# Moving the split of packed edge ids from the edge-matrix block to the tail of layer 0's Pool work, with its scratch re-placed

A Trainium2 kernel in raw Bass, reviewed for correctness before it was run.

## The reference

~~~python
import numpy as np
import jax
import jax.numpy as jnp
def _softmax(x, axis=-1):
    return jax.nn.softmax(x, axis=axis)
def _gelu(x):
    return jax.nn.gelu(x, approximate=True)
def _silu(x):
    return jax.nn.silu(x)
def _sigmoid(x):
    return jax.nn.sigmoid(x)
def _layernorm(x, axis=-1, eps=1e-05):
    m = jnp.mean(x, axis=axis, keepdims=True)
    v = jnp.var(x, axis=axis, keepdims=True)
    return (x - m) / jnp.sqrt(v + eps)
def _scatter_add(tgt, idx, src, axis=0):
    return tgt.at[idx].add(src)
def _segment_sum(src, seg, n):
    return jax.ops.segment_sum(src, seg, n)
kernel_name = 'mk_gnn_resnorm_d4_gnn_r8_581206'
def setup_inputs(seed: int=0):
    np.random.seed(seed)
    _w = jnp.asarray
    def _rec_inputs():
        import jax
        import jax.numpy as jnp
        _gk = jax.random.key(seed)
        x = -0.0002117 + 1 * jax.random.normal(jax.random.fold_in(_gk, 1), (1250, 512), jnp.float32)
        src = jax.random.randint(jax.random.fold_in(_gk, 2), (40000,), 0, 1250, jnp.int32)
        dst = jnp.minimum((1250 * jax.random.uniform(jax.random.fold_in(_gk, 3), (40000,)) ** 2.0).astype(jnp.int32), 9999)
        _o = jnp.argsort(dst, stable=True)
        src = src[_o]
        dst = dst[_o]
        edge_attr_128 = -5.16925e-05 + 1.00005 * jax.random.normal(jax.random.fold_in(_gk, 11), (40000, 128), jnp.float32)
        edge_weight = jax.random.uniform(jax.random.fold_in(_gk, 13), (40000,), jnp.float32, 0.0, 0.999996)
        return (x, src, dst, edge_attr_128, edge_weight)
    x, src, dst, edge_attr_128, edge_weight = _rec_inputs()
    def _L0_gnn_setup():
        import jax, jax.numpy as jnp
        import numpy as np
        N = 6250
        IN_CH = 512
        OUT_CH = 512
        DEG = 32
        E = N * DEG
        key = jax.random.key(seed)
        kx, kwc, kwn, kb, ke = jax.random.split(key, 5)
        x = jax.random.normal(kx, (N, IN_CH), dtype=jnp.float32)
        bound = 1.0 / np.sqrt(IN_CH)
        wc = jax.random.uniform(kwc, (IN_CH, OUT_CH), minval=-bound, maxval=bound, dtype=jnp.float32)
        wn = jax.random.uniform(kwn, (IN_CH, OUT_CH), minval=-bound, maxval=bound, dtype=jnp.float32)
        bias = jax.random.uniform(kb, (OUT_CH,), minval=-bound, maxval=bound, dtype=jnp.float32)
        src = jnp.repeat(jnp.arange(N, dtype=jnp.int64), DEG)
        dst = jax.random.randint(ke, (E,), 0, N, dtype=jnp.int64)
        edge_index = jnp.stack([src, dst], axis=0)
        return {'x': x, 'wc': wc, 'wn': wn, 'bias': bias, 'edge_index': edge_index}
    _L0_gnn_all = _L0_gnn_setup()
    _L0_gnn_in = {k: v for k, v in _L0_gnn_all.items() if k in ('wc', 'wn', 'bias')}
    del _L0_gnn_all
    def _L1_gnn_setup():
        import jax, jax.numpy as jnp
        import numpy as np
        D = 512
        H = 8
        DH = D // H
        F = 256
        L = 2
        N = 2500
        E = 40000
        EPS = 1e-05
        def _xavier(key, shape):
            fan_out, fan_in = (shape[-2], shape[-1])
            lim = float(np.sqrt(6.0 / (fan_in + fan_out)))
            return jax.random.uniform(key, shape, jnp.float32, -lim, lim)
        def _batchnorm(x, g, b):
            mu = jnp.mean(x, axis=0)
            var = jnp.mean(jnp.square(x - mu), axis=0)
            return (x - mu) * jax.lax.rsqrt(var + EPS) * g + b
        def _layernorm(x, g, b):
            mu = jnp.mean(x, axis=-1, keepdims=True)
            var = jnp.mean(jnp.square(x - mu), axis=-1, keepdims=True)
            return (x - mu) * jax.lax.rsqrt(var + EPS) * g + b
        key = jax.random.key(seed)
        ks = jax.random.split(key, 12)
        src = jax.random.normal(ks[0], (N, D), jnp.float32)
        edge_index = jax.random.randint(ks[1], (2, E), 0, N)
        return {'src': src, 'edge_index': edge_index, 'Wq': _xavier(ks[2], (L, D, D)), 'bq': jnp.zeros((L, D), jnp.float32), 'Wk': _xavier(ks[3], (L, D, D)), 'Wv': _xavier(ks[4], (L, D, D)), 'Wo': _xavier(ks[5], (L, D, D)), 'bo': jnp.zeros((L, D), jnp.float32), 'W1': _xavier(ks[6], (L, F, D)), 'b1': jnp.zeros((L, F), jnp.float32), 'W2': _xavier(ks[7], (L, D, F)), 'b2': jnp.zeros((L, D), jnp.float32), 'g1': jnp.ones((L, D), jnp.float32), 'beta1': jnp.zeros((L, D), jnp.float32), 'g2': jnp.ones((L, D), jnp.float32), 'beta2': jnp.zeros((L, D), jnp.float32), 'ln_g': jnp.ones((D,), jnp.float32), 'ln_b': jnp.zeros((D,), jnp.float32)}
    _L1_gnn_all = _L1_gnn_setup()
    _L1_gnn_in = {k: v for k, v in _L1_gnn_all.items() if k in ('Wq', 'bq', 'Wk', 'Wv', 'Wo', 'bo', 'W1', 'b1', 'W2', 'b2', 'g1', 'beta1', 'g2', 'beta2', 'ln_g', 'ln_b')}
    del _L1_gnn_all
    def _L2_gnn_setup():
        import jax, jax.numpy as jnp
        import numpy as np
        N = 1250
        E = 20000
        D_IN = 512
        D_OUT = 512
        key = jax.random.key(seed)
        k1, k2, k3, k4, k5 = jax.random.split(key, 5)
        x = jax.random.normal(k1, (N, D_IN), dtype=jnp.float32)
        edge_index = jax.random.randint(k2, (2, E), 0, N, dtype=jnp.int64)
        edge_attr = jax.random.uniform(k3, (E,), dtype=jnp.float32)
        W = jax.random.normal(k4, (D_IN, D_OUT), dtype=jnp.float32) * 0.05
        b = jax.random.normal(k5, (D_OUT,), dtype=jnp.float32) * 0.05
        return {'x': x, 'edge_index': edge_index, 'edge_attr': edge_attr, 'W': W, 'b': b}
    _L2_gnn_all = _L2_gnn_setup()
    _L2_gnn_in = {k: v for k, v in _L2_gnn_all.items() if k in ('W', 'b')}
    del _L2_gnn_all
    def _L3_gnn_setup():
        import jax, jax.numpy as jnp
        import numpy as np
        LN_EPS = 1e-05
        def layer_norm(x, g, b):
            m = jnp.mean(x, axis=-1, keepdims=True)
            v = jnp.mean(jnp.square(x - m), axis=-1, keepdims=True)
            return (x - m) * jax.lax.rsqrt(v + LN_EPS) * g + b
        key = jax.random.key(seed)
        ks = jax.random.split(key, 16)
        N, E, D, ED = (6250, 100000, 512, 128)
        s = lambda k, shape, fan: (jax.random.normal(k, shape, jnp.float32) * (1.0 / np.sqrt(fan))).astype(jnp.float32)
        return {'node_feats': jax.random.normal(ks[0], (N, D), jnp.float32), 'edge_index': jax.random.randint(ks[1], (2, E), 0, N, jnp.int64), 'edge_attr': jax.random.normal(ks[2], (E, ED), jnp.float32), 'W_edge': s(ks[3], (ED, D), ED), 'b_edge': jnp.zeros((D,), jnp.float32), 'eps': jnp.zeros((), jnp.float32), 'W1': s(ks[4], (D, 2 * D), D), 'b1': jnp.zeros((2 * D,), jnp.float32), 'g1': jnp.ones((2 * D,), jnp.float32), 'be1': jnp.zeros((2 * D,), jnp.float32), 'W2': s(ks[5], (2 * D, D), 2 * D), 'b2': jnp.zeros((D,), jnp.float32), 'g2': jnp.ones((D,), jnp.float32), 'be2': jnp.zeros((D,), jnp.float32), 'gA': jnp.ones((D,), jnp.float32), 'bA': jnp.zeros((D,), jnp.float32), 'M1': s(ks[6], (D, 2 * D), D), 'M2': s(ks[7], (2 * D, D), 2 * D), 'gB': jnp.ones((D,), jnp.float32), 'bB': jnp.zeros((D,), jnp.float32)}
    _L3_gnn_all = _L3_gnn_setup()
    _L3_gnn_in = {k: v for k, v in _L3_gnn_all.items() if k in ('W_edge', 'b_edge', 'eps', 'W1', 'b1', 'g1', 'be1', 'W2', 'b2', 'g2', 'be2', 'gA', 'bA', 'M1', 'M2', 'gB', 'bB')}
    del _L3_gnn_all
    return {'x': x, 'src': src, 'dst': dst, 'edge_attr_128': edge_attr_128, 'edge_weight': edge_weight, 'L0_gnn_wc': _L0_gnn_in['wc'], 'L0_gnn_wn': _L0_gnn_in['wn'], 'L0_gnn_bias': _L0_gnn_in['bias'], 'L1_gnn_Wq': _L1_gnn_in['Wq'], 'L1_gnn_bq': _L1_gnn_in['bq'], 'L1_gnn_Wk': _L1_gnn_in['Wk'], 'L1_gnn_Wv': _L1_gnn_in['Wv'], 'L1_gnn_Wo': _L1_gnn_in['Wo'], 'L1_gnn_bo': _L1_gnn_in['bo'], 'L1_gnn_W1': _L1_gnn_in['W1'], 'L1_gnn_b1': _L1_gnn_in['b1'], 'L1_gnn_W2': _L1_gnn_in['W2'], 'L1_gnn_b2': _L1_gnn_in['b2'], 'L1_gnn_g1': _L1_gnn_in['g1'], 'L1_gnn_beta1': _L1_gnn_in['beta1'], 'L1_gnn_g2': _L1_gnn_in['g2'], 'L1_gnn_beta2': _L1_gnn_in['beta2'], 'L1_gnn_ln_g': _L1_gnn_in['ln_g'], 'L1_gnn_ln_b': _L1_gnn_in['ln_b'], 'L2_gnn_W': _L2_gnn_in['W'], 'L2_gnn_b': _L2_gnn_in['b'], 'L3_gnn_W_edge': _L3_gnn_in['W_edge'], 'L3_gnn_b_edge': _L3_gnn_in['b_edge'], 'L3_gnn_eps': _L3_gnn_in['eps'], 'L3_gnn_W1': _L3_gnn_in['W1'], 'L3_gnn_b1': _L3_gnn_in['b1'], 'L3_gnn_g1': _L3_gnn_in['g1'], 'L3_gnn_be1': _L3_gnn_in['be1'], 'L3_gnn_W2': _L3_gnn_in['W2'], 'L3_gnn_b2': _L3_gnn_in['b2'], 'L3_gnn_g2': _L3_gnn_in['g2'], 'L3_gnn_be2': _L3_gnn_in['be2'], 'L3_gnn_gA': _L3_gnn_in['gA'], 'L3_gnn_bA': _L3_gnn_in['bA'], 'L3_gnn_M1': _L3_gnn_in['M1'], 'L3_gnn_M2': _L3_gnn_in['M2'], 'L3_gnn_gB': _L3_gnn_in['gB'], 'L3_gnn_bB': _L3_gnn_in['bB']}
def reference(x, src, dst, edge_attr_128, edge_weight, L0_gnn_wc, L0_gnn_wn, L0_gnn_bias, L1_gnn_Wq, L1_gnn_bq, L1_gnn_Wk, L1_gnn_Wv, L1_gnn_Wo, L1_gnn_bo, L1_gnn_W1, L1_gnn_b1, L1_gnn_W2, L1_gnn_b2, L1_gnn_g1, L1_gnn_beta1, L1_gnn_g2, L1_gnn_beta2, L1_gnn_ln_g, L1_gnn_ln_b, L2_gnn_W, L2_gnn_b, L3_gnn_W_edge, L3_gnn_b_edge, L3_gnn_eps, L3_gnn_W1, L3_gnn_b1, L3_gnn_g1, L3_gnn_be1, L3_gnn_W2, L3_gnn_b2, L3_gnn_g2, L3_gnn_be2, L3_gnn_gA, L3_gnn_bA, L3_gnn_M1, L3_gnn_M2, L3_gnn_gB, L3_gnn_bB):
    import jax
    import jax.numpy as jnp
    def _L0_gnn_ref(x, wc, wn, bias, edge_index):
        import jax, jax.numpy as jnp
        import numpy as np
        N = 6250
        IN_CH = 512
        OUT_CH = 512
        DEG = 32
        E = N * DEG
        alpha = x @ wc
        beta = x @ wn
        src, dst = (edge_index[0], edge_index[1])
        sums = jax.ops.segment_sum(beta[dst], src, num_segments=x.shape[0])
        counts = jax.ops.segment_sum(jnp.ones_like(src, dtype=beta.dtype), src, num_segments=x.shape[0])
        gamma = sums / counts[:, None]
        return alpha + gamma + bias
    def _L1_gnn_ref(src, edge_index, Wq, bq, Wk, Wv, Wo, bo, W1, b1, W2, b2, g1, beta1, g2, beta2, ln_g, ln_b):
        import jax, jax.numpy as jnp
        import numpy as np
        D = 512
        H = 8
        DH = D // H
        F = 256
        L = 2
        N = 2500
        E = 40000
        EPS = 1e-05
        def _xavier(key, shape):
            fan_out, fan_in = (shape[-2], shape[-1])
            lim = float(np.sqrt(6.0 / (fan_in + fan_out)))
            return jax.random.uniform(key, shape, jnp.float32, -lim, lim)
        def _batchnorm(x, g, b):
            mu = jnp.mean(x, axis=0)
            var = jnp.mean(jnp.square(x - mu), axis=0)
            return (x - mu) * jax.lax.rsqrt(var + EPS) * g + b
        def _layernorm(x, g, b):
            mu = jnp.mean(x, axis=-1, keepdims=True)
            var = jnp.mean(jnp.square(x - mu), axis=-1, keepdims=True)
            return (x - mu) * jax.lax.rsqrt(var + EPS) * g + b
        n = src.shape[0]
        scaling = float(DH) ** (-0.5)
        tgt = edge_index[1]
        srcidx = edge_index[0]
        x = src
        for l in range(L):
            q = ((x @ Wq[l].T + bq[l]) * scaling).reshape(n, H, DH)
            k = (x @ Wk[l].T).reshape(n, H, DH)
            v = (x @ Wv[l].T).reshape(n, H, DH)
            scores = jnp.einsum('ehd,ehd->eh', q[tgt], k[srcidx])
            m = jax.ops.segment_max(scores, tgt, num_segments=n)
            p = jnp.exp(scores - m[tgt])
            s = jax.ops.segment_sum(p, tgt, num_segments=n)
            w = p / (s[tgt] + 1e-16)
            agg = jax.ops.segment_sum(w[:, :, None] * v[srcidx], tgt, num_segments=n)
            attn = agg.reshape(n, D) @ Wo[l].T + bo[l]
            x = _batchnorm(x + attn, g1[l], beta1[l])
            ff = jax.nn.relu(x @ W1[l].T + b1[l]) @ W2[l].T + b2[l]
            x = _batchnorm(x + ff, g2[l], beta2[l])
        return _layernorm(x, ln_g, ln_b)
    def _L2_gnn_ref(x, edge_index, edge_attr, W, b):
        import jax, jax.numpy as jnp
        import numpy as np
        N = 1250
        E = 20000
        D_IN = 512
        D_OUT = 512
        n = x.shape[0]
        row, col = (edge_index[0], edge_index[1])
        loop = jnp.arange(n, dtype=edge_index.dtype)
        row_f = jnp.concatenate([row, loop])
        col_f = jnp.concatenate([col, loop])
        ew = jnp.concatenate([edge_attr, jnp.ones((n,), dtype=edge_attr.dtype)])
        deg = jax.ops.segment_sum(ew, col_f, num_segments=n)
        dinv = jnp.where(deg > 0, jax.lax.rsqrt(deg), 0.0)
        norm = dinv[row_f] * ew * dinv[col_f]
        h = x @ W
        msg = h[row_f] * norm[:, None]
        out = jax.ops.segment_sum(msg, col_f, num_segments=n)
        return out + b
    def _L3_gnn_ref(node_feats, edge_index, edge_attr, W_edge, b_edge, eps, W1, b1, g1, be1, W2, b2, g2, be2, gA, bA, M1, M2, gB, bB):
        import jax, jax.numpy as jnp
        import numpy as np
        LN_EPS = 1e-05
        def layer_norm(x, g, b):
            m = jnp.mean(x, axis=-1, keepdims=True)
            v = jnp.mean(jnp.square(x - m), axis=-1, keepdims=True)
            return (x - m) * jax.lax.rsqrt(v + LN_EPS) * g + b
        N = node_feats.shape[0]
        src, dst = (edge_index[0], edge_index[1])
        edge_emb = edge_attr @ W_edge + b_edge
        msg = jax.nn.relu(node_feats[src] + edge_emb)
        aggr = jax.ops.segment_sum(msg, dst, num_segments=N)
        h = (1.0 + eps) * node_feats + aggr
        h = jax.nn.gelu(layer_norm(h @ W1 + b1, g1, be1), approximate=False)
        h = jax.nn.gelu(layer_norm(h @ W2 + b2, g2, be2), approximate=False)
        h = layer_norm(node_feats + h, gA, bA)
        m = jax.nn.gelu(h @ M1, approximate=False) @ M2
        return layer_norm(h + m, gB, bB)
    edge_index = jnp.stack([src, dst])
    x = _layernorm(x + _L0_gnn_ref(x, L0_gnn_wc, L0_gnn_wn, L0_gnn_bias, edge_index), axis=-1)
    x = _layernorm(x + _L1_gnn_ref(x, edge_index, L1_gnn_Wq, L1_gnn_bq, L1_gnn_Wk, L1_gnn_Wv, L1_gnn_Wo, L1_gnn_bo, L1_gnn_W1, L1_gnn_b1, L1_gnn_W2, L1_gnn_b2, L1_gnn_g1, L1_gnn_beta1, L1_gnn_g2, L1_gnn_beta2, L1_gnn_ln_g, L1_gnn_ln_b), axis=-1)
    x = _layernorm(x + _L2_gnn_ref(x, edge_index, edge_weight, L2_gnn_W, L2_gnn_b), axis=-1)
    x = _layernorm(x + _L3_gnn_ref(x, edge_index, edge_attr_128, L3_gnn_W_edge, L3_gnn_b_edge, L3_gnn_eps, L3_gnn_W1, L3_gnn_b1, L3_gnn_g1, L3_gnn_be1, L3_gnn_W2, L3_gnn_b2, L3_gnn_g2, L3_gnn_be2, L3_gnn_gA, L3_gnn_bA, L3_gnn_M1, L3_gnn_M2, L3_gnn_gB, L3_gnn_bB), axis=-1)
    return x
_drawn_inputs = setup_inputs
def setup_inputs(seed=0):
    import zlib
    import numpy as np
    out = dict(_drawn_inputs(seed))
    spreads = {'L1_gnn_bq': (0.0, 0.344),
     'L1_gnn_bo': (0.0, 2.0),
     'L1_gnn_b1': (0.0, 0.276),
     'L1_gnn_b2': (0.0, 2.0),
     'L1_gnn_g1': (1.0, 0.2),
     'L1_gnn_beta1': (0.0, 0.1),
     'L1_gnn_g2': (1.0, 0.2),
     'L1_gnn_beta2': (0.0, 0.1),
     'L1_gnn_ln_g': (1.0, 0.2),
     'L1_gnn_ln_b': (0.0, 0.1),
     'L3_gnn_b_edge': (0.0, 0.275),
     'L3_gnn_b1': (0.0, 2.0),
     'L3_gnn_g1': (1.0, 0.2),
     'L3_gnn_be1': (0.0, 0.1),
     'L3_gnn_b2': (0.0, 0.1),
     'L3_gnn_g2': (1.0, 0.2),
     'L3_gnn_be2': (0.0, 0.1),
     'L3_gnn_gA': (1.0, 0.2),
     'L3_gnn_bA': (0.0, 0.1),
     'L3_gnn_gB': (1.0, 0.2),
     'L3_gnn_bB': (0.0, 0.1)}
    factors = {'L0_gnn_bias': 3.191}
    for name, (base, spread) in spreads.items():
        noise = np.random.default_rng([zlib.crc32(name.encode()), seed]).standard_normal(out[name].shape)
        drawn = base * np.exp(spread * noise) if base else spread * noise
        out[name] = jnp.asarray(drawn.astype(out[name].dtype))
    for name, factor in factors.items():
        out[name] = (out[name] * factor).astype(out[name].dtype)
    return out
~~~

## The kernel before

This version passed the check below.

Parts that the change does not touch are left out, as marked.

~~~python
import collections
import concourse.bass as bass
from concourse import mybir
F32 = mybir.dt.float32
F32R = mybir.dt.float32r
F16 = mybir.dt.float16
BF16 = mybir.dt.bfloat16
I32 = mybir.dt.int32
U32 = mybir.dt.uint32
U16 = mybir.dt.uint16
ALU = mybir.AluOpType
ACT = mybir.ActivationFunctionType
AX = mybir.AxisListType.X
P = 128
N = 1250
D = 512
E = 40000
NB = -(-N // P)
NP = NB * P
KC = D // P
EC = 320
EP = E // EC
assert EP * EC == E and EP <= P
GT = 4
GE = GT * P
REC = 4
C3 = 417
W3 = 3 * C3
WIDE = (0, C3, 2 * C3)
NK3 = 3 * NB
NG = (E + NB * (GE - 1)) // GE
NT = NG * GT
NPAIR = NG + 2 * NB
NTX = NT + GT
assert NT <= 512 and NG % 4 == 0
H = 8
DH = D // H
HP = H // 2
FF = 256
LAYERS = 2
ED = 128
D2 = 2 * D
EPS = 1e-5
BATCHES = ((0, 4), (4, 8), (8, NB))
ARENA, ARENA_END = 16512, 229344
NEVER = -2.0 ** 100
BOUND = 2.0 ** 64
class Steps:
    def __init__(self, nc, eng, sem):
        self.sem, self.eng, self.n = nc.alloc_semaphore(sem) if isinstance(sem, str) else sem, eng, 0
# ... lines 51 to 98 left out
IDENT_MADE, TRIANGLE_MADE, ROWS_MADE, PART_MADE, PADS_MADE = 4, 5, 9, 11, 12
# ... lines 100 to 124 left out
MOVED = (0, 1, 3)
PARTS_OF = (lambda k, high, low, c: k.rec[0:EP, c, 0:1], lambda k, high, low, c: k.rec[0:EP, c, 1:2], lambda k, high, low, c: k.rec[0:EP, c, 3:4],
            lambda k, high, low, c: high[0:EP, c:c + 1].bitcast(F32), lambda k, high, low, c: low[0:EP, c:c + 1].bitcast(F32))
BY_DVE = ((list(enumerate(PARTS_OF))[0:1]), (list(enumerate(PARTS_OF))[0:2]))
BY_ACT = ((list(enumerate(PARTS_OF))[1:]), (list(enumerate(PARTS_OF))[2:]))
CLEARED, BY_POOL, BY_DVE_LAST = 19, 10, 0
PE_COLS = 168
PARTS = 5
SHOTS, UPDATE = 9, 4
def updates_to(column):
    return column // UPDATE + 1
DENSE, FIRST_DENSE = 3, 4
# ... lines 137 to 150 left out
def sort_edges(nc, k, a):
    S = nc.alloc_semaphore
# ... lines 153 to 205 left out
    FIRST_SCANS, ACT_BEHIND, DVE_BEHIND = 10, 3, 5
    def dense_bank(n):
        return n % DENSE
    with nc.Block() as block:
        T, THROUGH, AHEAD, M, PAIRS, FROM = range(6)
        @block.sync
        def _(sp):
# ... lines 213 to 234 left out
            sp.wait_ge(read_back, 16)
        @block.gpsimd
        def _(pool):
            constants(pool, k, made)
# ... lines 239 to 447 left out
                    pe.matmul(ps_off[:, 0:NK3], k.before[:], small[:, T, :], start=True, stop=True).then_inc(offsets_ready, 1)
                    pe.matmul(ps_tot[:, 0:NK3], k.ones[:, 0:P], small[:, T, :], start=True, stop=True).then_inc(offsets_ready, 1)
                if b >= DENSE:
                    pe.wait_ge(xt_copied, b - DENSE + 1)
                for c in range(KC):
                    t = pe.transpose(ps_d[:, b % DENSE, c * P:(c + 1) * P], k.alpha[:, b, c * P:(c + 1) * P], k.ident[:])
                t.then_inc(x_transposed, 1)
            pe.wait_ge(xt_copied, NB)
            for n in range(FIRST_DENSE - 1):
                dense(n)
            sum_terms(0, 8)
            dense(FIRST_DENSE - 1)
            sum_terms(8, NK3).then_inc(pos_summed, 1)
            pe.wait_ge(pos_ready, 1)
            for c in range(PE_COLS):
                u = c % SHOTS
                pe.wait_ge(rows_hot, c + 1)
                pe.wait_ge(cols_weighted, c + 1)
                for q in range(PARTS):
                    m = pe.matmul(ps_p[:, q, :], col_part[0:EP, u, q, :], row_hot[0:EP, u, :], start=(c == 0), stop=(c == PE_COLS - 1))
                if c % UPDATE == UPDATE - 1 or c == PE_COLS - 1:
                    m.then_inc(tile_placed, 1)
                n = dense_behind(c)
                if n is not None and n < 2 * NB:
                    dense(n)
                if n == 2 * NB:
                    pe.wait_ge(alpha_summed, NB - 2)
                    pe.wait_ge(pair_values_made, 1)
                    for j in range(4):
                        m = pe.matmul(ps_rows[:, j, :], of_pair[:, j:j + 1], k.ident[:], start=True, stop=True)
                    m.then_inc(pair_rows_made, 1)
                if c == PE_COLS - 1:
                    pe.wait_ge(tile_placed, updates_to(c))
                    pe.sem_inc(placed, 2)
        @block.scalar
        def _(act):
            act.wait_ge(loaded, 48)
            act.copy(k.rec[:, :, 0], src_i[:]).then_inc(rec_copied, 1)
            act.copy(k.rec[:, :, 2], ew_s[:]).then_inc(rec_copied, 1)
            act.copy(ew_high[:], ew_s[:]).then_inc(w_high_made, 1)
            for b in range(NB):
                act.wait_ge(x_transposed, b + 1)
                act.copy(xt[:, :, b * P:(b + 1) * P], ps_d[:, b % DENSE, :].rearrange("p (c n) -> p c n", c=KC)).then_inc(xt_copied, 1)
            def copy_beta(n):
                act.wait_ge(dense_done, n + 1)
                act.copy(k.beta[:, n, :], ps_d[:, dense_bank(n), :])
                act.copy(k.beta_whole[:, n, :], ps_d[:, dense_bank(n), :]).then_inc(beta_copied, 1)
            for n in range(FIRST_DENSE):
                copy_beta(n)
            act.wait_ge(id_made, 2)
            act.wait_ge(rec_copied, 2)
            act.wait_ge(w_low_made, 1)
            for c in range(PE_COLS):
                u = c % SHOTS
                act.wait_ge(cols_hot, c + 1)
                if c >= SHOTS:
                    act.wait_ge(tile_placed, updates_to(c - SHOTS))
                for q, part in BY_ACT[c % 2]:
                    last = act.activation(col_part[0:EP, u, q, :], col_hot[0:EP, u, :], ACT.Copy, scale=part(k, ew_high, ew_low, c))
                last.then_inc(cols_weighted, 1)
                if c >= ACT_BEHIND:
                    n = dense_behind(c - ACT_BEHIND)
                    if n is not None and n < NB:
                        copy_beta(n)
            act.wait_ge(placed, 1)
            act.copy(pe_w[:], ps_p[:, 3, :]).then_inc(high_copied, 1)
            for i in range(CLEARED - BY_DVE_LAST - BY_POOL):
                act.activation(acc_c[:, i, :], k.node_row[:, 0:512], ACT.Copy, scale=0.0)
            for q, (part, to) in enumerate(zip(MOVED, (k.src_idx, k.slot_dst, k.id_idx))):
                act.wait_ge(merged, q + 1)
                act.copy(to[:], slots[:, :, part])
ROUND = 1.5 * 2.0 ** 23
def take_ids_apart(nc, k, pool, parts):
    me = Steps(nc, pool, "numbers_pool")
    dst, number, above, below = (parts[:, q, :] for q in range(4))
    def divide(x, q, rest, by):
        me.then(pool.tensor_scalar(q, x, 1.0 / by, -(by - 1) / 2 / by, ALU.mult, ALU.add))
        me.then(pool.tensor_scalar(q, q, ROUND, None, ALU.add))
        me.then(pool.tensor_scalar(q, q, -ROUND, None, ALU.add))
        me.then(pool.tensor_scalar(below, q, -float(by), None, ALU.mult))
        me.then(pool.tensor_tensor(rest, x, below, ALU.add))
    me.then(pool.tensor_copy(number, k.id_idx[:].bitcast(I32)))
    me.then(pool.tensor_copy(dst, k.slot_dst[:]))
    divide(dst, above, k.slot_dst[:], 256)
    me.then(pool.tensor_scalar(dst, above, 8.0, None, ALU.mult))
    divide(number, above, number, 512)
    me.then(pool.tensor_tensor(dst, dst, above, ALU.add))
    me.then(pool.tensor_scalar(dst, dst, float(EC), None, ALU.mult))
    me.then(pool.tensor_tensor(number, dst, number, ALU.add))
    me.then(pool.tensor_copy(k.id_idx[:], number))
def edge_matrices(nc, k):
    S = nc.alloc_semaphore
    hots_built, chunk_done, added = S("hots_built"), S("chunk_done"), S("chunk_added")
    weighted = S("hots_weighted")
    r = Region(nc, k.acc_end, ARENA_END)
    hot_src = r.take("hot_src", [P, 2, GT, C3 + 1], BF16)
    hot_dst, hot_first = r.take("hot_dst", [P, 2, P, GT], BF16), r.take("hot_first", [P, 2, P, GT], BF16)
    hot_rest = r.take("hot_rest", [P, 2, GT, 2, P], BF16)
    acc_c, acc_a = (m[:].rearrange("p b n -> p (b n)") for m in (k.acc_c, k.acc_a))
    words = k.words[:].rearrange("p i h -> p (i h)").bitcast(I32)
    parts = r.take("number_parts", [P, 4, NT], F32)
    with nc.Block() as block:
        @block.gpsimd
        def _(pool):
            take_ids_apart(nc, k, pool, parts)
        @block.vector
        def _(dve):
            held = dve.alloc_register("pair_word")
            def load(turn):
                dve.reg_load(held, words[0:1, bass.ds(turn, 1)])
            def word_held():
                return dve.snap(held, min_val=0, max_val=2 ** 31 - 1)
            def group_at(word, shift):
                return ((word >> shift) & 127).with_bounds(min_val=0, max_val=NG), ((word >> shift + 7) & 3).with_bounds(min_val=0, max_val=2)
            def build(g, u, group, third):
                tile0, col = dve.snap(group * GT), dve.snap(third * C3)
                def of_tiles(values):
                    return values[:, bass.ds(tile0, GT)].unsqueeze(1).to_broadcast([P, P, GT])
                dve.tensor_tensor(hot_dst[:, u], k.row_of_each[:], of_tiles(k.slot3_dst), ALU.is_equal).then_inc(hots_built, 1)
                for j in range(GT):
                    if j == 2:
                        dve.wait_ge(hots_built, g * 2 + 1)
                        dve.tensor_tensor(hot_first[:, u], hot_dst[:, u], of_tiles(k.slot_w0), ALU.mult)
                    last = dve.tensor_scalar(hot_src[:, u, j, 0:C3], k.node_row[:, bass.ds(col, C3)], k.slot3_src[:, bass.ds(tile0 + j, 1)], None, ALU.is_equal)
                last.then_inc(hots_built, 1)
            def add(g, u, block_of, third, following=None):
                to = dve.snap(block_of * NP + third * C3)
                dve.wait_ge(added, g * 2 + 4)
                for c, acc in enumerate((acc_c, acc_a)):
                    dve.wait_ge(chunk_done, g * 2 + c + 5)
                    rows = acc[:, bass.ds(to, C3)]
                    dve.tensor_tensor(rows, k.bank[:, 2 * u + c, 0:C3], rows, ALU.add).then_inc(added, 1)
                    if c == 0 and following is not None:
                        load(following)
            def add_first(g, word):
                add(g, 0, (word >> 27).with_bounds(min_val=0, max_val=NB - 1), ((word >> 25) & 3).with_bounds(min_val=0, max_val=2))
            def add_second(g, word, following=None):
                add(g, 1, ((word >> 9) & 15).with_bounds(min_val=0, max_val=NB - 1), ((word >> 7) & 3).with_bounds(min_val=0, max_val=2), following)
            dve.sem_inc(added, 4)
            load(NPAIR // 2)
            build(0, 0, *group_at(word_held(), 0))
            load(0)
            with dve.Fori(0, NPAIR // 2 - 1) as i:
                word = word_held()
                build(i * 2 + 1, 1, *group_at(word, 0))
                add_first(i * 2, word)
                build(i * 2 + 2, 0, *group_at(word, 16))
                add_second(i * 2 + 1, word, i + 1)
            word = word_held()
            build(NPAIR - 1, 1, *group_at(word, 0))
            add_first(NPAIR - 2, word)
            add_second(NPAIR - 1, word)
        @block.scalar
        def _(act):
            with act.Fori(0, NPAIR // 2) as i:
                for u in range(2):
                    g = i * 2 + u
                    act.wait_ge(chunk_done, g * 2 + 2)
                    tile0 = act.value_load(k.tile0[0:1, bass.ds(g, 1)], min_val=0, max_val=NT)
                    act.wait_ge(hots_built, g * 2 + 1)
                    for j in range(GT):
                        for q in range(2):
                            last = act.activation(hot_rest[:, u, j, q, :], hot_dst[:, u, :, j], ACT.Copy, scale=k.slot_w[:, 1 + q, bass.ds(tile0 + j, 1)])
                    last.then_inc(weighted, 1)
        @block.tensor
        def _(pe):
            pe.sem_inc(chunk_done, 4)
            with pe.Fori(0, NPAIR // 2) as i:
                for u in range(2):
                    g = i * 2 + u
                    pe.wait_ge(hots_built, g * 2 + 2)
                    for c in range(2):
                        pe.wait_ge(added, g * 2 + c + 1)
                        for j in range(GT):
                            m = pe.matmul(k.bank[:, 2 * u + c, 0:C3], (hot_dst, hot_first)[c][:, u, :, j], hot_src[:, u, j, 0:C3],
                                          start=(j == 0), stop=(c == 0 and j == GT - 1))
                        if c:
                            pe.wait_ge(weighted, g + 1)
                            for j in range(GT):
                                for q in range(2):
                                    m = pe.matmul(k.bank[:, 2 * u + c, 0:C3], hot_rest[:, u, j, q, :], hot_src[:, u, j, 0:C3],
                                                  start=False, stop=(j == GT - 1 and q == 1))
                        m.then_inc(chunk_done, 1)
class Features:
    def __init__(self, nc, k, a):
        S = nc.alloc_semaphore
        self.k, self.a = k, a
        self.staged, self.passed = S("ids_staged"), S("features_passed")
        self.got, self.saved = [S(f"features_got{u}") for u in range(FRING)], [S(f"features_saved{u}") for u in range(FRING)]
    def places(self, nc, ids_at, rows_at):
        self.ids = ids_at.take("ids", [P, LAYER_GROUPS * GT], U32)
        self.rows = rows_at.take("feature_rows", [P, FRING, GT * ED], F32)
    def gather(self, pool, l):
        k, ids, rows = self.k, self.ids, self.rows
        first, ahead = l * LAYER_GROUPS, FRING // 2
        end = first + LAYER_GROUPS
        def load(g):
            for j in range(GT):
                t = (g - first) * GT + j
                pool.indirect_dma_start(out=rows[:, g % FRING, j * ED:(j + 1) * ED], out_offset=None, in_=self.a.edge_attr_128,
                                        in_offset=bass.IndirectOffsetOnAxis(ap=ids[:, t:t + 1], axis=0)).then_inc(self.got[g % FRING], 16)
        pool.tensor_copy(ids[:], k.id_idx[:, first * GT:end * GT]).then_inc(self.staged, 1)
        gate(pool, self.staged, l + 1, self.passed)
        for g in range(first, first + ahead):
            load(g)
        for g in range(first, end):
            if g + ahead < end:
                if g + ahead >= first + FRING:
                    gate(pool, self.saved[(g + ahead) % FRING], 16 * ((g + ahead) // FRING), self.passed)
                load(g + ahead)
            gate(pool, self.got[g % FRING], 16 * GT * (g // FRING + 1), self.passed)
            pool.dma_start(k.features_dram[g, :, :], rows[:, g % FRING, :]).then_inc(self.saved[g % FRING], 16)
        for u in range(FRING):
            gate(pool, self.saved[u], 16 * end // FRING, self.passed)
LAYER_GROUPS = NG // LAYERS
FRING = 4
assert LAYERS * LAYER_GROUPS == NG and LAYER_GROUPS % FRING == 0
def layer0(nc, k, a, following):
    S = nc.alloc_semaphore
    gamma_done, y_done, sources_summed, sources_counted = S("gamma_done"), S("y0_done"), S("sources_summed"), S("sources_counted")
    var_ready, dev_ready, x1_ready, x1_stored = S("var0_ready"), S("dev0_ready"), S("x1_ready"), S("x1_stored")
    x1t_done, x1t_copied = S("x1t_transposed"), S("x1t_copied")
    minus_made, absent = S("minus_one_made"), S("absent_masked")
    beta_split, high_made, low_made = S("beta_split"), S("count_high_made"), S("count_low_made")
    counts_above, logs_made, logs_masked = S("counts_above"), S("logs_made"), S("logs_masked")
    GAMMAS, COUNTED = 6, 2
    ROWS = 3
    TURNED = Q_RING
    FIRST_TURNED = 4
    at_turned, at_copied, at_stored, deg_summed = S("at_turned"), S("at_copied"), [S(f"at_stored{u}") for u in range(ROWS)], S("deg_summed")
    at_rows = Region(nc, k.acc_end, ARENA_END).take("at_rows", [P, ROWS, NP], F32)
    r = Region(nc, k.acc_end - 4 * NB * NP, k.tail - 4 * KC * NP)
    of_source, above = r.take("of_source", [P, NP], F32), r.take("counts_above", [P, 2, NP], F32)
    over_turned = r
    biases = Region(nc, k.row_of_each_end - 64, k.row_of_each_end)
    minus_one, never = biases.take("minus_one", [P, 1], F32), biases.take("never", [P, 1], F32)
    over_rows, over_slots = Region(nc, k.node_row_at, k.row_of_each_end - 64), Region(nc, k.rec_at, k.beta_end)
    low_early = [over_rows.take("beta_low0", [P, D], F32R)] + [over_slots.take(f"beta_low{1 + i}", [P, D], F32R) for i in range(7)]
    over_matrix = over_turned
    low_late = [over_matrix.take(f"beta_low{8 + i}", [P, D], F32R) for i in range(2)]
    beta_low = low_early + low_late
    after_weights = Region(nc, following.wq_at + 4 * KC * D + 8 * KC * D, k.tail - 4 * KC * NP)
    inv = after_weights.take("inv0", [P, NB], F32)
    norm = Norm(nc, after_weights, "norm0", NB)
    over_x1t = Region(nc, k.tail - 4 * KC * NP, k.tail)
    count_high, count_low = over_x1t.take("count_high", [P, 2, NB, P], F32R), over_x1t.take("count_low", [P, 2, NB, P], F32R)
    first_high = Region(nc, k.acc_end + 4 * ROWS * NP, ARENA_END - 4 * NB * D).take("first_count_high", [P, NB, P], F32R)
    y = k.alpha
    def high_of(s):
        return first_high[:] if s == 0 else count_high[:, s % 2]
    with nc.Block() as block:
        @block.gpsimd
        def _(pool):
            def beta_rest(b):
                pool.tensor_tensor(beta_low[b][:], k.beta_whole[:, b, :], k.beta[:, b, :].bitcast(F32), ALU.subtract).then_inc(beta_split, 1)
            for b in range(len(low_early)):
                beta_rest(b)
            pool.wait_ge(at_turned, NB)
            pool.wait_ge(deg_summed, 1)
            for b in range(NB - len(low_late), NB):
                beta_rest(b)
            for s in range(NB):
                pool.wait_ge(high_made, s + 1)
                if s >= 2:
                    pool.wait_ge(gamma_done, s - 1)
                pool.tensor_tensor(count_low[:, s % 2], k.acc_c[:, :, s * P:(s + 1) * P], high_of(s).bitcast(F32), ALU.subtract).then_inc(low_made, 1)
        @block.tensor
        def _(pe):
            for s in range(NB):
                if s >= 2:
                    pe.wait_ge(at_copied, s - 1)
                for b in range(NB):
                    t = pe.transpose(k.bank[:, 4 * (s % 2) + b // 4, b % 4 * P:(b % 4 + 1) * P], k.acc_a[:, b, s * P:(s + 1) * P], k.ident[:])
                t.then_inc(at_turned, 1)
            for s in range(NB):
                if s == 0:
                    pe.wait_ge(at_copied, NB - 1)
                if s == 4:
                    pe.wait_ge(at_copied, NB)
                if s >= GAMMAS:
                    pe.wait_ge(y_done, s - GAMMAS + 1)
                to = k.bank[:, s % GAMMAS, :]
                pe.wait_ge(high_made, s + 1)
                for b in range(NB):
                    pe.matmul(to, high_of(s)[:, b, :], k.beta[:, b, :], start=(b == 0), stop=False)
                for b in range(NB):
                    if s == 0:
                        pe.wait_ge(beta_split, b + 1)
                    pe.matmul(to, high_of(s)[:, b, :], beta_low[b][:], start=False, stop=False)
                pe.wait_ge(low_made, s + 1)
                for b in range(NB):
                    m = pe.matmul(to, count_low[:, s % 2, b, :], k.beta[:, b, :], start=False, stop=(b == NB - 1))
                m.then_inc(gamma_done, 1)
                if s == COUNTED:
                    pe.wait_ge(sources_summed, 1)
                    for i in range(NB):
                        m = pe.matmul(k.bank[:, 7, i:i + 1], of_source[:, i * P:(i + 1) * P], k.ones[:, 0:1], start=True, stop=True)
                    m.then_inc(sources_counted, 1)
            pe.wait_ge(y_done, NB)
            for b in range(NB):
                pe.wait_ge(x1_ready, b + 1)
                if b >= len(TURNED):
                    pe.wait_ge(x1t_copied, b - len(TURNED) + 1)
                for c in range(KC):
                    t = pe.transpose(k.bank[:, TURNED[b % len(TURNED)], c * P:(c + 1) * P], y[:, b, c * P:(c + 1) * P], k.ident[:])
                t.then_inc(x1t_done, 1)
                if b == len(TURNED) - 1:
                    for c in range(KC):
                        turn_weight(pe, k, following, 0, c)
            def bank_free(n):
                pe.wait_ge(x1t_copied, NB - len(TURNED) + n + 1)
            project_tensor(pe, k, following, bank_free, True)
        @block.scalar
        def _(act):
            def high(s):
                act.copy(high_of(s), k.acc_c[:, :, s * P:(s + 1) * P]).then_inc(high_made, 1)
            high(0)
            act.wait_ge(minus_made, 2)
            for s in range(NB):
                act.wait_ge(at_turned, s + 1)
                if s >= ROWS:
                    act.wait_ge(at_stored[s % ROWS], 16 * (s // ROWS))
                act.copy(at_rows[:, s % ROWS, 0:2 * 512].rearrange("p (b n) -> p b n", n=512), k.bank[:, 4 * (s % 2):4 * (s % 2) + 2, :])
                act.copy(at_rows[:, s % ROWS, 2 * 512:NP], k.bank[:, 4 * (s % 2) + 2, 0:NP - 2 * 512]).then_inc(at_copied, 1)
            act.wait_ge(deg_summed, 1)
            high(1)
            high(2)
            for s in range(NB):
                if s >= 2:
                    act.wait_ge(logs_masked, s - 1)
                act.activation(above[:, s % 2, :], k.acc_c[:, s, :], ACT.Relu, bias=minus_one[:]).then_inc(counts_above, 1)
                if s == 0:
                    for u in range(ROWS):
                        act.wait_ge(at_stored[u], 16 * len(range(u, NB, ROWS)))
                act.activation(k.log_counts[:, s, :], k.acc_c[:, s, :], ACT.Relu, bias=never[:], scale=NEVER).then_inc(absent, 1)
                act.wait_ge(counts_above, s + 1)
                act.activation(above[:, s % 2, :], above[:, s % 2, :], ACT.Ln, bias=1.0).then_inc(logs_made, 1)
                if s + 3 < NB:
                    act.wait_ge(gamma_done, s + 2)
                    act.wait_ge(low_made, s + 2)
                    high(s + 3)
            act.wait_ge(var_ready, 1)
            act.sqrt(norm.dev[:], norm.var[:]).then_inc(dev_ready, 1)
            act.wait_ge(logs_masked, NB)
            for b in range(NB):
                if b == FIRST_TURNED:
                    for c in range(KC):
                        weight_high(act, k, following, 0, c)
                act.wait_ge(x1t_done, b + 1)
                columns, turned_rows = slice(b * P, (b + 1) * P), k.bank[:, TURNED[b % len(TURNED)], :].rearrange("p (c n) -> p c n", c=KC)
                act.copy(following.x_high[:, :, columns], turned_rows).then_inc(following.x_high_made, 1)
                act.copy(k.x1t[:, :, columns], turned_rows).then_inc(x1t_copied, 1)
            act.wait_ge(x1_stored, 16 * NB)
            project_scalar(act, k, following)
        @block.vector
        def _(dve):
            me = Steps(nc, dve, "layer0_dve")
            dve.memset(minus_one[:], -1.0).then_inc(minus_made, 1)
            dve.memset(never[:], -NEVER).then_inc(minus_made, 1)
            dve.tensor_reduce(k.deg[:], k.acc_a[:], axis=AX, op=ALU.add).then_inc(deg_summed, 1)
            dve.wait_ge(at_turned, NB)
            dve.wait_ge(deg_summed, 1)
            me.then(dve.tensor_tensor(of_source[:], k.acc_c[:, 0, :], k.acc_c[:, 1, :], ALU.add))
            for b in range(2, NB):
                last = dve.tensor_tensor(of_source[:], of_source[:], k.acc_c[:, b, :], ALU.add)
                if b < NB - 1:
                    me.then(last)
# ... lines 815 to 834 left out
            for b in range(NB):
# ... lines 836 to 841 left out
                dve.tensor_tensor(following.x_low[:, :, columns], k.x1t[:, :, columns], following.x_high[:, :, columns].bitcast(F32),
                                  ALU.subtract).then_inc(following.x_low_made, 1)
            dve.wait_ge(logs_masked, NB)
            dve.wait_ge(x1_stored, 16 * NB)
            project_vector(dve, me, k, following)
        @block.sync
        def _(sp):
# ... lines 849 to 857 left out
            for b in range(NB):
                sp.wait_ge(x1_ready, b + 1)
                sp.dma_start(k.x1_dram[b * P:(b + 1) * P, :], y[:, b, :]).then_inc(x1_stored, 16)
            sp.wait_ge(x1_stored, 16 * NB)
            project_sync(sp, k, following)
def exact(pe, to, left, right, chunks, arrive=None):
# ... lines 864 to 874 left out
EVEN = ((0, C3 + 1), (C3 + 1, C3 + 1), (2 * C3 + 2, C3 - 1))
W3E = EVEN[2][0] + EVEN[2][1]
PIECES = (EVEN[0], EVEN[1], (EVEN[2][0], NP - EVEN[2][0]))
Q_RING = (6, 2, 3, 4, 5)
AHEAD_Q = len(Q_RING)
K_TURNS, V_TURNS = AHEAD_Q, 12 + AHEAD_Q - 1
def project_state(nc, k, at):
    S = at.sem
    at.w_turned, at.w_high, at.w_low = S("wqkv_turned"), S("wqkv_high"), S("wqkv_low")
    at.x_high_made, at.x_full_made, at.x_low_made = S("px_high_made"), S("px_full_made"), S("px_low_made")
    at.v_loaded, at.v_turned, at.v_ready = S("vectors_loaded"), S("vectors_turned"), S("vectors_ready")
    at.q_done, at.k_done, at.val_done = S("q_done"), S("k_done"), S("v_done")
    at.q_copied, at.k_copied, at.v_high_made, at.v_low_made = S("q_copied"), S("k_copied"), S("v_high_made"), S("v_low_made")
    at.bq_scaled = S("bq_scaled")
    at.split, at.saved = S("qk_split"), S("qk_saved")
    r = Region(nc, at.temps, k.tail - 4 * KC * NP)
    at.high, at.low = r.take("qk_high", [P, 2, NP], F32R), r.take("qk_low", [P, 2, NP], F32R)
    at.x_high, at.x_low = r.take("px_high", [P, KC, NP], F32R), r.take("px_low", [P, KC, NP], F32R)
    r_rows_a = r.at
    assert r_rows_a == at.wq_at
    w_a = Region(nc, at.wq_at + 4 * KC * D, k.tail - 4 * KC * NP).take("wqkv_a", [P, 2, KC, D], F32R)
    at.whole = Region(nc, at.val_start, at.temps).take("qk_whole", [P, 2, NP], F32)
    r = Region(nc, at.temps - 4 * KC * D - 8 * KC * D, at.temps)
    w_b, rows_b = r.take("wqkv_b", [P, 2, KC, D], F32R), r.take("wqkv_rows_b", [P, KC, D], F32)
    at.w_rows, at.w_in = (at.wq_rows, rows_b, at.wq_rows), (w_a, w_b, w_a)
    at.tiles(at.temps, r_rows_a)
def load_vectors(sp, a, l, at):
    row = 0
# ... lines 903 to 930 left out
def project_tensor(pe, k, at, bank_free, by_blocks):
# ... lines 932 to 941 left out
    if by_blocks:
        for n in range(AHEAD_Q):
            bank_free(n)
            if n < 3:
                pe.wait_ge(at.x_low_made, (4, 7, NB)[n])
            for i in range(KC):
                m = part(n, i)
            m.then_inc(at.q_done, 1)
    else:
        for i in range(KC - 1):
            pe.wait_ge(at.x_low_made, i + 1)
            for n in range(AHEAD_Q):
                if i == 0:
                    bank_free(n)
                part(n, i)
        for n in range(AHEAD_Q):
            if n < 3:
                pe.wait_ge(at.x_low_made, KC + n)
            part(n, KC - 1).then_inc(at.q_done, 1)
    for n in range(AHEAD_Q, 24):
# ... lines 962 to 1026 left out
BLOCKS = H * NB
THIRD = EVEN[0][1]
SCORES = 3 * THIRD
HALF = NB // 2
# ... lines 1031 to 1039 left out
def attend(nc, k, a, l, at, features):
    S = at.sem
# ... lines 1042 to 1047 left out
    AHEAD = 3
# ... lines 1049 to 1061 left out
    UNITS = 2
    def unit(i):
        return flat[:, (4 + i % UNITS * 2) * 512:(4 + i % UNITS * 2) * 512 + HALF * P]
    def batch_rows(m):
        h, at0 = m // HALF, m % HALF * 2 * P
        v0 = DH * (h % 2)
        return v0, DH - v0, at.agg[v0:v0 + DH, h // 2, at0:at0 + 2 * P], slice(m % 2 * 2 * P, (m % 2 + 1) * 2 * P)
    at.wo_rows_at(at.val_start + 4 * NB * P * (H - 3))
    spread_all = Region(nc, at.val_start + 4 * NB * P, at.temps).take("inv_spread", [P, HP, NB, P], F32)
    def spread_inv(pair):
        return spread_all[:, pair, :, :]
    with nc.Block() as block:
        @block.gpsimd
        def _(pool):
            features.gather(pool, l)
# ... lines 1077 to 1228 left out
def finish_layer(nc, k, a, l, at, following, entry):
    S = at.sem
# ... lines 1231 to 1240 left out
    FP = FF // P
    OTHERS = 4
    WEIGHTS = 2
    affine_ready = S("bn_affine_ready")
    turns = [(0, c, KC, wo[:, c, :]) for c in range(KC)] + [(1, c, FP, w1[:, c, :]) for c in range(KC)] + [(2, c, KC, w2[:, c, :]) for c in range(FP)]
    with nc.Block() as block:
        @block.sync
        def _(sp):
# ... lines 1249 to 1256 left out
            else:
                load_entry(sp, k, a, entry)
        @block.gpsimd
        def _(pool):
            if following:
# ... lines 1262 to 1343 left out
        def _(dve):
            me = Steps(nc, dve, at.sem("finish_dve"))
            def add_and_norm(done, added, bias, gain, beta, turn):
# ... lines 1347 to 1357 left out
                def lower(o):
                    for j, (first, wide) in enumerate(PIECES if o == KC - 1 else ((0, NP),)):
                        dve.wait_ge(following.x_full_made, o + j + 1)
                        dve.tensor_tensor(following.x_low[:, o, first:first + wide], k.x1t[:, o, first:first + wide],
                                          following.x_high[:, o, first:first + wide].bitcast(F32), ALU.subtract).then_inc(following.x_low_made, 1)
                for n in range(3 * KC):
                    o, c = n // 3, WIDE[n % 3]
# ... lines 1365 to 1387 left out
def layer_state(nc, k, a, l):
    at = Names()
    def sem(name):
        return nc.alloc_semaphore(f"{name}_{l}")
# ... lines 1392 to 1398 left out
    at.agg_end = r.at + 4 * HP * NP
    at.val_start = r.at + 4 * NP
    r = Region(nc, at.val_start, k.tail - 4 * KC * NP)
    at.val = r.take("val", [P, H, NB, P], F32R)
    at.temps = r.at
    by_parity = at.val[:].rearrange("p (h u) b n -> p h u b n", u=2)
    at.val_high = lambda u: by_parity[:, :, u, :, u * DH:(u + 1) * DH]
# ... lines 1406 to 1432 left out
    at.wo_rows_at, at.load_wo = wo_rows, load_wo
    at.wq_at = at.temps + 2 * 4 * 2 * NP + 2 * 4 * KC * NP
    at.wq_rows = Region(nc, at.wq_at, k.tail - 4 * KC * NP).take("wqkv_rows_a", [P, KC, D], F32)
    at.w_loaded = [sem(f"wqkv_loaded{j}") for j in range(3)]
# ... lines 1437 to 1446 left out
ERING = 4
def message_weights(nc, k):
    m = Names()
    S = nc.alloc_semaphore
# ... lines 1451 to 1464 left out
def entry_of_layer2(nc, k):
    entry = Names()
    S = nc.alloc_semaphore
# ... lines 1468 to 1479 left out
NORM_BATCHES = ((0, 2), (2, 6), (6, NB))
def layer2(nc, k, a, messages, entry):
    S = nc.alloc_semaphore
    TILES = 2
# ... lines 1484 to 1508 left out
    with nc.Block() as block:
        @block.sync
        def _(sp):
# ... lines 1512 to 1530 left out
            sp.wait_ge(table_stored, 16 * NB)
        @block.gpsimd
        def _(pool):
            pool.wait_ge(rows_loaded[0], 16)
# ... lines 1535 to 1685 left out
WHOLE = 0
XRING = 4
# ... lines 1688 to 1691 left out
PAIR = lowered(1, GT - 1)
def edge_messages(nc, k, a, messages):
    S = nc.alloc_semaphore
# ... lines 1695 to 1708 left out
    with nc.Block() as block:
        @block.sync
        def _(sp):
# ... lines 1712 to 1714 left out
            with sp.Fori(0, (NG - ERING) // ERING) as i:
                for v in range(ERING):
                    g = NG % ERING + ERING + v
                    sp.wait_ge(turned_e, i * ERING + g - ERING + 1)
                    messages.load(sp, i * ERING + g, g % ERING)
        @block.gpsimd
        def _(pool):
            for g in range(NG):
# ... lines 1723 to 1870 left out
def widen(nc, k, a):
    S = nc.alloc_semaphore
# ... lines 1873 to 1893 left out
    with nc.Block() as block:
        @block.sync
        def _(sp):
# ... lines 1897 to 1900 left out
            sp.dma_start(bias[:], row_of(a.L3_gnn_b1)).then_inc(bias_loaded, 16)
        @block.gpsimd
        def _(pool):
            for c in (0, 2):
# ... lines 1905 to 2006 left out
def finish_model(nc, k, a, out):
    S = nc.alloc_semaphore
# ... lines 2009 to 2019 left out
    NPIECES = 2 * KC
    FIRST, SECOND = ((0, 2), (2, 4), (4, 6), (6, 8), (8, NB)), ((0, 2), (2, 4), (4, 6), (6, 8), (8, 9), (9, NB))
# ... lines 2022 to 2040 left out
    WB = 4 * 2 * 2 * KC * P
# ... lines 2042 to 2050 left out
    TURNS, RING = (2, 3), (4, 5, 6, 7, 0, 1)
# ... lines 2052 to 2066 left out
    with nc.Block() as block:
        @block.sync
        def _(sp):
# ... lines 2070 to 2093 left out
            sp.wait_ge(stored, 16 * NB)
        @block.gpsimd
        def _(pool):
            for b in range(NB):
# ... lines 2098 to 2273 left out
def program(nc, a, out):
    Region.times.clear()
    k = Names()
    k.slots3_dram = nc.dram_tensor("slots3_dram", (P * NT, REC), F32).ap()
    k.at_dram = nc.dram_tensor("at_dram", (NB, P, NB, P), F32).ap()
    k.table_dram = nc.dram_tensor("table_dram", (NP, D), F32).ap()
    k.qk_dram = nc.dram_tensor("qk_dram", (4, HP, P, NP), F32).ap()
    k.features_dram = nc.dram_tensor("features_dram", (NG, P, GT * ED), F32).ap()
    k.x1_dram = nc.dram_tensor("x1_dram", (NP, D), F32).ap()
    k.bank = nc.alloc_psum_tensor("bank", [P, 8, 512], F32)
# ... lines 2284 to 2349 left out
_INS = ["x", "src", "dst", "edge_attr_128", "edge_weight", "L0_gnn_wc", "L0_gnn_wn", "L0_gnn_bias",
# ... lines 2351 to 2355 left out
def kernel(**inputs):
# ... lines 2357 to 2361 left out
    for name in _INS:
# ... lines 2363 to 2365 left out
        a.__dict__[name] = nc.dram_tensor(f"in_{name}", array.shape, mybir.dt.from_np(array.dtype), kind="ExternalInput").ap()
    out = nc.dram_tensor("out_0", (N, D), F32, kind="ExternalOutput").ap()
# ... lines 2368 to 2370 left out
~~~

## The change

`take_ids_apart` turns the packed `k.slot_dst` and `k.id_idx` into a destination and an edge number. Its result is not needed until the feature gathers of the attention block. The change takes it out of `edge_matrices` and runs it on the Pool queue of `layer0`, after the `count_low` products, where Pool would otherwise idle while the other engines project Q, K and V. The 5632-byte scratch `number_parts` goes into the next layer's value area, in the gap between `qk_whole` and the second weight buffer. Two waits hold it back until layer 0's own buffers there are dead.

~~~diff
--- before.py
+++ after.py
@@ -544,13 +544,9 @@
     hot_dst, hot_first = r.take("hot_dst", [P, 2, P, GT], BF16), r.take("hot_first", [P, 2, P, GT], BF16)
     hot_rest = r.take("hot_rest", [P, 2, GT, 2, P], BF16)
     acc_c, acc_a = (m[:].rearrange("p b n -> p (b n)") for m in (k.acc_c, k.acc_a))
     words = k.words[:].rearrange("p i h -> p (i h)").bitcast(I32)
-    parts = r.take("number_parts", [P, 4, NT], F32)
     with nc.Block() as block:
-        @block.gpsimd
-        def _(pool):
-            take_ids_apart(nc, k, pool, parts)
         @block.vector
         def _(dve):
             held = dve.alloc_register("pair_word")
             def load(turn):
@@ -692,8 +688,9 @@
     over_x1t = Region(nc, k.tail - 4 * KC * NP, k.tail)
     count_high, count_low = over_x1t.take("count_high", [P, 2, NB, P], F32R), over_x1t.take("count_low", [P, 2, NB, P], F32R)
     first_high = Region(nc, k.acc_end + 4 * ROWS * NP, ARENA_END - 4 * NB * D).take("first_count_high", [P, NB, P], F32R)
     y = k.alpha
+    parts = Region(nc, following.val_start + 4 * 2 * NP, following.temps).take("number_parts", [P, 4, NT], F32)
     def high_of(s):
         return first_high[:] if s == 0 else count_high[:, s % 2]
     with nc.Block() as block:
         @block.gpsimd
@@ -710,8 +707,11 @@
                 pool.wait_ge(high_made, s + 1)
                 if s >= 2:
                     pool.wait_ge(gamma_done, s - 1)
                 pool.tensor_tensor(count_low[:, s % 2], k.acc_c[:, :, s * P:(s + 1) * P], high_of(s).bitcast(F32), ALU.subtract).then_inc(low_made, 1)
+            pool.wait_ge(x1_stored, 16 * NB)
+            pool.wait_ge(following.x_low_made, NB)
+            take_ids_apart(nc, k, pool, parts)
         @block.tensor
         def _(pe):
             for s in range(NB):
                 if s >= 2:
~~~

## The check

The check is the build for the chip, then a run in the instruction-level simulator with its race detector on. The run must end, and the outputs must be finite and agree with the reference within bounds. The ways it can end:

A. it passes
B. a data race: two accesses to the same memory (SBUF, PSUM or DRAM) that nothing orders, a PSUM bank conflict among them
C. a semaphore race: a wait that different increments can meet, or an increment or clear that is not ordered with a wait and can change what the wait sees
D. deadlock or hang: instructions wait on each other for ever, whether the build finds the cycle, the simulator stops, or the run times out
E. NaN or inf turns up in an output or on the way
F. wrong values: finite, but they differ from the reference by more than the check allows
G. a read of memory that was never written or still holds another tile's data, or an access out of bounds
H. the build refuses the kernel: no space, an operand or instruction that the hardware rules do not allow, or a check of the builder such as low-precision accumulation
I. the chip stops the program with an error

## The review, before the run

**Placement of `number_parts`.** NT = 352, so `[P, 4, NT]` F32 is 5632 bytes per partition. It starts at `val_start + 4 * 2 * NP`, which is offset 10240, and ends at offset 15872.
- `at.whole` is `[P, 2, NP]` F32 and covers 0 to 10240. It does not overlap.
- `val` is 8·10·128·4 = 40960 bytes. `w_b` starts at `at.temps - 4 * KC * D - 8 * KC * D`, offset 16384 if `val_start` needs no padding. It does not overlap, with 512 bytes to spare.

**Entry side.** Layer 0's earlier tenants of this area must be finished.
- `x1_stored` at 16·NB covers the DMA reads of `y`.
- `x_low_made` at NB follows every transpose and every `x1t` copy. The ScalarE queue reaches those copies only after `act.wait_ge(logs_masked, NB)` and after its waits on all `at_stored`.
- The last `gamma_done` precedes `y_done`, so matmul reads of `beta_low`, `first_high` and the count buffers are over.
- The entry looks safe.

**Exit side.** This deserves the least trust. `at.val` is `r.take("val", [P, H, NB, P], F32R)` at the same `val_start`. A head takes 5120 bytes, so offsets 10240 to 15872 are all ten blocks of head 2 plus block 0 of head 3.
- The V projection belongs to the same block. `project_tensor`, `project_scalar` and `project_vector` are called inside layer 0's `nc.Block()`. `project_state` makes `val_done`, `v_high_made` and `v_low_made` for them, and `V_TURNS` puts the V weight into the same sequence. The body of the V copies is not shown.
- `val_high(u)` spans every head pair, so head 2 is written by the V copies.
- Those writes need an edge from Pool's last use of `parts`. Pool's last signal that another engine waits for is `low_made`, before `take_ids_apart` starts. Inside, `Steps(nc, pool, "numbers_pool")` counts only Pool's own steps.
- No wait on that semaphore is added to ScalarE, VectorE or TensorE, and the diff touches none of the project functions. The block's end comes after both parties.

So Pool's 17 elementwise steps and the V copies into heads 2 and 3 are unordered. Both start from `x_low_made`. Pool needs perhaps ten to twenty microseconds, and V comes behind 24 Q and K pieces, so Pool probably finishes first and the values come out right. That is timing, not a semaphore. The existing overlays in `val` have natural release signals: `split` for `qk_whole`, and K's matmuls for `w_b`. `number_parts` has none.

**Old home.** Under `edge_matrices` the scratch had its own range in `Region(nc, k.acc_end, ARENA_END)`, and the block end released it. Removing its Pool function leaves `hot_*` unchanged. `parts` was taken last, so nothing else moves.

**`slot_dst` and `id_idx`.** `features.gather` reads `k.id_idx` in the attention block, so it already outlived layer 0. The edge matrices use `slot3_dst`, a different tensor. No shown layer 0 line reads the packed values. Hidden lines leave a small doubt.

**Deadlock.** Pool's new waits are on VectorE and DMA work that needs only `beta_split` and `low_made` from Pool, and all ten increments of each are issued earlier. No cycle.

**Semaphores.** `x1_stored` reaches 160 from ten DMAs and the wait is for the full total. `x_low_made` reaches exactly 10 in layer 0. Both are safe.

**Dtypes and numerics.** The operations are unchanged and have no PSUM operand, which Pool could not access (the Trainium skill, "GPSIMD Engine Reference"). Every row of `parts` is written before it is read.

**Chances.** A 17%, B 74%, C 1%, D 1%, E 1%, F 2%, G 2%, H 2%, I 0%.

Forecast: B.

## The result

The version failed with a data race.

~~~text
RaceCondition: Single-core race (core 0)
WRITE(val_86) without proper synchronization with prior op READ(number_parts_4944) which is Pool instruction #210, but this WRITE is only synchronized with Pool instructions through #194.
Prior Instruction I-5020 :  PL TensorTensor wait:S[numbers_pool]>=15 out=[dt.float32@number_parts_4944_set+352:[[1408, 128], [1, 352]]] in=[dt.float32@number_parts_4944_set:[[1408, 128], [1, 352]], dt.float32@number_parts_4944_set+352:[[1408, 128], [1, 352]]] op=AluOpType.add  update:S[numbers_pool]++1
Current Instruction I-6279 : ACT TensorCopy wait:S[v_done_0]>=1 out=[dt.float32r@val_86_set:[[10240, 128], [2560, 4], [1, 64]]] in=[dt.float32@bank_set+2560:[[4096, 128], [128, 4], [1, 64]]]  update:S[v_high_made_0]++1
  Fil
~~~

## The repair

A later version passed the same check. Against the failing version:

~~~diff
--- before.py
+++ after.py
@@ -513,33 +513,33 @@
             act.copy(pe_w[:], ps_p[:, 3, :]).then_inc(high_copied, 1)
             for i in range(CLEARED - BY_DVE_LAST - BY_POOL):
                 act.activation(acc_c[:, i, :], k.node_row[:, 0:512], ACT.Copy, scale=0.0)
             for q, (part, to) in enumerate(zip(MOVED, (k.src_idx, k.slot_dst, k.id_idx))):
                 act.wait_ge(merged, q + 1)
                 act.copy(to[:], slots[:, :, part])
 ROUND = 1.5 * 2.0 ** 23
 def take_ids_apart(nc, k, pool, parts):
     me = Steps(nc, pool, "numbers_pool")
-    dst, number, above, below = (parts[:, q, :] for q in range(4))
-    def divide(x, q, rest, by):
-        me.then(pool.tensor_scalar(q, x, 1.0 / by, -(by - 1) / 2 / by, ALU.mult, ALU.add))
-        me.then(pool.tensor_scalar(q, q, ROUND, None, ALU.add))
-        me.then(pool.tensor_scalar(q, q, -ROUND, None, ALU.add))
-        me.then(pool.tensor_scalar(below, q, -float(by), None, ALU.mult))
-        me.then(pool.tensor_tensor(rest, x, below, ALU.add))
+    number, above, below = (parts[:, q, :] for q in range(3))
+    def divide(x, by):
+        me.then(pool.tensor_scalar(above, x, 1.0 / by, -(by - 1) / 2 / by, ALU.mult, ALU.add))
+        me.then(pool.tensor_scalar(above, above, ROUND, None, ALU.add))
+        me.then(pool.tensor_scalar(above, above, -ROUND, None, ALU.add))
+        me.then(pool.tensor_scalar(below, above, -float(by), None, ALU.mult))
+        me.then(pool.tensor_tensor(x, x, below, ALU.add))
+    def add_to_number(times):
+        me.then(pool.tensor_scalar(below, above, float(times), None, ALU.mult))
+        me.then(pool.tensor_tensor(number, number, below, ALU.add))
     me.then(pool.tensor_copy(number, k.id_idx[:].bitcast(I32)))
-    me.then(pool.tensor_copy(dst, k.slot_dst[:]))
-    divide(dst, above, k.slot_dst[:], 256)
-    me.then(pool.tensor_scalar(dst, above, 8.0, None, ALU.mult))
-    divide(number, above, number, 512)
-    me.then(pool.tensor_tensor(dst, dst, above, ALU.add))
-    me.then(pool.tensor_scalar(dst, dst, float(EC), None, ALU.mult))
-    me.then(pool.tensor_tensor(number, dst, number, ALU.add))
+    divide(number, 512)
+    add_to_number(EC)
+    divide(k.slot_dst[:], 256)
+    add_to_number(8 * EC)
     me.then(pool.tensor_copy(k.id_idx[:], number))
 def edge_matrices(nc, k):
     S = nc.alloc_semaphore
     hots_built, chunk_done, added = S("hots_built"), S("chunk_done"), S("chunk_added")
     weighted = S("hots_weighted")
     r = Region(nc, k.acc_end, ARENA_END)
     hot_src = r.take("hot_src", [P, 2, GT, C3 + 1], BF16)
     hot_dst, hot_first = r.take("hot_dst", [P, 2, P, GT], BF16), r.take("hot_first", [P, 2, P, GT], BF16)
     hot_rest = r.take("hot_rest", [P, 2, GT, 2, P], BF16)
@@ -683,19 +683,19 @@
     low_late = [over_matrix.take(f"beta_low{8 + i}", [P, D], F32R) for i in range(2)]
     beta_low = low_early + low_late
     after_weights = Region(nc, following.wq_at + 4 * KC * D + 8 * KC * D, k.tail - 4 * KC * NP)
     inv = after_weights.take("inv0", [P, NB], F32)
     norm = Norm(nc, after_weights, "norm0", NB)
     over_x1t = Region(nc, k.tail - 4 * KC * NP, k.tail)
     count_high, count_low = over_x1t.take("count_high", [P, 2, NB, P], F32R), over_x1t.take("count_low", [P, 2, NB, P], F32R)
     first_high = Region(nc, k.acc_end + 4 * ROWS * NP, ARENA_END - 4 * NB * D).take("first_count_high", [P, NB, P], F32R)
     y = k.alpha
-    parts = Region(nc, following.val_start + 4 * 2 * NP, following.temps).take("number_parts", [P, 4, NT], F32)
+    parts = Region(nc, following.val_start - 4 * NP, following.val_start).take("number_parts", [P, 3, NT], F32)
     def high_of(s):
         return first_high[:] if s == 0 else count_high[:, s % 2]
     with nc.Block() as block:
         @block.gpsimd
         def _(pool):
             def beta_rest(b):
                 pool.tensor_tensor(beta_low[b][:], k.beta_whole[:, b, :], k.beta[:, b, :].bitcast(F32), ALU.subtract).then_inc(beta_split, 1)
             for b in range(len(low_early)):
                 beta_rest(b)
~~~

## Which parts matter

Each of these was run through the same check:

- only the part of the repair at lines 522 to 536 (from `dst, number, above, below = (parts[:, q, :] for q in range(4))`) of the failing version: failed with a data race, as before
- only the part of the repair at lines 692 to 692 (from `parts = Region(nc, following.val_start + 4 * 2 * NP, following.temps).`) of the failing version: was refused by the build ("IndexError: index 3 for dimension 1 is out of range [0, 3) for [128, 3, 352]. Note bass does not support negative indexing. /   line 696, in layer0: @block.gpsimd /   line 713, in _: take_ids_apart(nc, k, pool, parts)")

## Why

**The fault.** The change puts the scratch of `take_ids_apart` inside the next layer's V matrix:

`parts = Region(nc, following.val_start + 4 * 2 * NP, following.temps).take("number_parts", [P, 4, NT], F32)`

`val` starts at `val_start` and holds 10240 elements per partition, 1280 for each head. The scratch begins 10240 bytes in, which is element 2560, the first element of head 2. It is 4 · 352 = 1408 elements long, so it covers head 2 and block 0 of head 3.

**Who writes there.** The V copies run inside layer 0's block, because `project_scalar(act, k, following)` is called there. The tool names one ACT copy with the pattern `[2560, 4], [1, 64]` from the start of `val`. That is `val_high(0)` for block 0: columns 0 to 63 of heads 0, 2, 4 and 6. Its second run covers elements 2560 to 2623, which are elements 0 to 63 of the `dst` plane.

**Who reads there.** The Pool instruction waits for `numbers_pool` at 15, reads planes 0 and 1, and writes plane 1. Counting the steps of `take_ids_apart`:

- two copies make 2 and the first `divide` makes 7;
- the product by 8 makes 8 and the second `divide` makes 13;
- the sum into `dst` makes 14 and the product by `EC` makes 15.

Step 16 is `me.then(pool.tensor_tensor(number, dst, number, ALU.add))`, the last reader of `dst`.

**What is missing.** The added waits on `x1_stored` and `x_low_made` order Pool behind earlier work. Nothing orders the V copies behind Pool. As far as the lines are shown, the chain from Pool to the copy's `v_done_0` leaves Pool at the last `low_made`, which Pool raises before the first step. The numbers agree: #210 less #194 is 16, so ACT is ordered behind Pool up to just before step 1, if each step is one instruction.

**The repair.** The line that cures the race is the new placement, `Region(nc, following.val_start - 4 * NP, following.val_start)`. It ends where `val` begins, so no write into `val` can touch the scratch. No wait is added: the two accesses no longer share bytes, so this is a cure and does not merely silence the check.

The gap is 4 · NP = 5120 bytes. Four planes need 5632 bytes and three need 4224. The rewrite of `take_ids_apart` therefore exists to fit. It drops the `dst` plane, divides `k.slot_dst[:]` in place, and adds `EC` and `8 * EC` multiples through `below`. The result is the same sum: the remainder of the number plus EC · (8 · high + middle).

**What the runs of parts decide.**

- The rewrite alone still raced. Its planes still begin at head 2, and the smaller use does not leave the V columns.
- The placement alone was refused with `IndexError: index 3 for dimension 1 is out of range [0, 3) for [128, 3, 352]`, because the old function still takes `range(4)` planes.

So the move removes the race, and the rewrite makes the move possible. Four planes at the new address were not run; by size they do not fit the given range. Keeping the old address and making the V writers wait for Pool's last step was not run either.

**Not settled.** The report names one pair of accesses. Other V copies into head 2 and into block 0 of head 3 fall in the same range, but were not reported separately. Nothing shows whether any value came out wrong. The lines that use the gap below `val_start` are partly left out; that it is free at that time rests on the later version having passed.

## On a chip

It could do harm: Pool and ScalarE have their own instruction streams and are ordered only by semaphores (the Trainium skill, "Trainium Architecture — The Big Picture"), and the code gives no such order here. If a V copy landed between a Pool step's write to the scratch and a later step's read of it, Pool would compute edge ids from V values, and a Pool write after a V copy would spoil V in heads 2 and 3. Whether the timing on a chip ever lets that happen was not shown.

## The review in hindsight

The review was right. The deciding step was to ask about the exit side apart from the entry side: "Those writes need an edge from Pool's last use of `parts`. Pool's last signal that another engine waits for is `low_made`, before `take_ids_apart` starts."

It had already turned the offsets into heads ("all ten blocks of head 2 plus block 0 of head 3") and noted that the V projection is called inside the same block, so the block's end could not help. The report agrees with these: the ACT copy waits on `v_done_0`, its 2560-element step reaches head 2, and the last ordered Pool instruction is 16 before the read.

Two statements rested on little. "Pool needs perhaps ten to twenty microseconds" has no line or measurement behind it, and the forecast did not need it. The remark that `qk_whole` and `w_b` are released by `split` and by K's matmuls was also stated without a quoted wait.

## What to carry to other kernels

When scratch is moved into memory that a later stage owns, check two edges: the old tenant's last use before the scratch's first write, and the scratch's last use before the new tenant's first write. Waits added in front of the moved work supply only the first edge. Convert the byte range into the new tenant's own indices and see whether that tenant writes within the same block. If no cheap edge exists, a range that the tenant does not use removes the conflict with that tenant, though the scratch may have to shrink to fit; the other users of the new range need the same two checks.
